# A change to a kernel

A Trainium2 kernel in raw Bass. Each change is traced through the code before it is run; then its result is given, and at the end why.

## The inputs

From the reference program:

~~~python
kernel_name = 'mk_adj_resnorm_d4_adj_128_c7d676'
~~~

The reference program's inputs, by name, type and shape:

~~~text
x: float32 [2708, 128]
adj: float32 [2708, 2708]
L0_gnn_W: float32 [128, 128]
L0_gnn_a: float32 [256, 1]
L1_gnn_W: float32 [128, 128]
L1_gnn_b: float32 [128]
L2_gnn_W: float32 [128, 128]
L2_gnn_a: float32 [64]
L3_gnn_msg_w: float32 [128, 256]
L3_gnn_msg_b: float32 [128]
L3_gnn_upd_w: float32 [128, 256]
L3_gnn_upd_b: float32 [128]
L3_gnn_ln_w: float32 [128]
L3_gnn_ln_b: float32 [128]
~~~

## The kernel

This version passes the check below. Parts that the changes do not touch are left out, as marked.

~~~python
from contextlib import ExitStack
import concourse.bass as bass
from concourse import mybir
F32 = mybir.dt.float32
BF16 = mybir.dt.bfloat16
I32 = mybir.dt.int32
U32 = mybir.dt.uint32
ALU = mybir.AluOpType
ACT = mybir.ActivationFunctionType
AX = mybir.AxisListType
P = 128
D = 128
HEADS, HD = 4, 32
# ... lines 14 to 16 left out
BANK = 512
NB = 22
SEGS = 8
SEG = 340
W2 = D + HEADS
# ... lines 22 to 28 stand in the diff
CAP = 3
EDGE = 2 * 64 + 65
GROUPS2 = [(0, 4), (4, 4), (8, 4), (12, 4), (16, 3), (19, 2), (21, 1)]
# ... lines 32 to 37 left out
O1, O2, O3 = 2 * D + 1, D + HEADS, 3 * D
# ... lines 39 to 45 left out
    def __init__(self, eng, sem, per_call=0, always=None):
        self.eng, self.sem, self.per_call, self.always = eng, sem, per_call, always
# ... lines 48 to 51 left out
    def done(self, instruction, apart=False):
        instruction.then_inc(self.sem, 1)
        self.count += 1
        if apart:
            wait_apart(self.eng, self.always, [(self.sem, self.base + self.count)])
        else:
            self.eng.wait_ge(self.sem, self.base + self.count)
def build(nc, x, xT, adj, adjT, w0, w0T, a0, w1T, b1, w2, w2T, a2, wsT, wdT, msg_b, u1T, u2T, upd_b, ln_w, ln_b, out):
    N = x.shape[0]
    LAST = N - P * (NB - 1)
# ... lines 62 to 73 left out
    with ctx:
        def sb(name, shape, dt=F32, life=ctx):
            return life.enter_context(nc.sbuf_tensor(name, shape, dt))
        def sem(name):
            return ctx.enter_context(nc.semaphore(name))
        def flat(buffer, at, n, w):
            return buffer[:, :, :].rearrange("p a b -> p (a b)")[:, at:at + n * w].rearrange("p (n w) -> p n w", w=w)
        def rn(n):
            return P if n < NB - 1 else LAST
        chunks = [(c, min(BANK, N - c)) for c in range(0, N, BANK)]
        CH = len(chunks)
        def blocks_of(c):
            return list(range(4 * c, min(4 * c + 4, NB)))
        def mm(pe, dst, lhsT, rhs, start, stop):
            return pe.matmul(dst, lhsT, rhs, start=start, stop=stop, skip_group_check=True)
        ident, ones = sb("ident", [P, P]), sb("ones", [P, P])
        others, before = sb("others", [P, P]), sb("before", [P, P])
        owned = sb("owned", [P, NB])
        iota = sb("iota", [P, CAP * P])
# ... lines 93 to 99 stand in the diff
        a0_s, a2_s = sb("a0_s", [P, 1]), sb("a2_s", [P, 2 * HEADS])
        w3c, u2T_s = sb("w3c", [P, 3 * D]), sb("u2T_s", [P, D])
        b1_b, b3_b = sb("b1_b", [P, D]), sb("b3_b", [P, 2 * D])
        lnw_b, lnb_b = sb("lnw_b", [P, D]), sb("lnb_b", [P, D])
        wa_sum, thr = sb("wa_sum", [P, 1]), sb("thr", [P, 1])
        flag = sb("flag", [P, 1], I32)
        X = sb("X", [P, NB, D])
# ... lines 107 to 109 left out
        T8, diag = T9[:, :, 0:TOP], T9[:, :, TOP]
# ... lines 111 to 113 left out
        u3 = sb("u3", [P, NB, 4], BF16)
        w3 = sb("w3", [P, NB, 32], BF16)
        zd = sb("zd", [P, NB, 2])
# ... lines 117 to 121 left out
        dinv = sb("dinv", [P, 2, NB])
# ... lines 123 to 137 left out
        ring = sb("ring", [P, RING, N], life=life)
        binT = sb("binT", [P, 2, N], BF16, life=life)
        rows = sb("rows", [P, ROWS, N], life=life)
        xT_s = sb("xT_s", [P, NB * D], life=life)
# ... lines 142 to 148 left out
        j64 = sb("j64", [P, SEGS * 8], life=life)
        look = sb("look", [P, TOP, SEGS * 8], life=life)
        found = sb("found", [P, TOP], life=life)
# ... lines 152 to 158 stand in the diff
        layer2_life = ExitStack()
        G2 = sb("G2", [P, NB, D], life=layer2_life)
        sum2 = sb("sum2", [P, 2, 4, D], life=layer2_life)
# ... lines 162 to 207 left out
        ps = ctx.enter_context(nc.psum_tensor("ps", [P, 8 * BANK], F32))
        def bank(b, at=0, width=BANK):
            return ps[:, b * BANK + at:b * BANK + at + width]
        acc = ps[:, 6 * BANK:6 * BANK + D]
        trn = ps[:, 6 * BANK + D:6 * BANK + 2 * D]
        prj = ps[:, 7 * BANK:8 * BANK]
        list_bank = ps[:, 6 * BANK + BANK // 2:8 * BANK].rearrange("p (k e) -> p k e", e=BANK // 2)
        threes = [(q, min(3, GP - q)) for q in range(0, GP, 3)]
        def yps(g):
            return ps[:, 3 * g * BANK:3 * g * BANK + GP * D].rearrange("p (q d) -> p q d", d=D)
        def p2ps(c, m):
            at, w = (6 + c % 2) * BANK, D + 2 * HEADS
            return ps[:, at:at + m * w].rearrange("p (q w) -> p q w", w=w)
        s_const = sem("s_const")
        s_w, s_x, s_w2, s_diag, s_xl = sem("s_w"), sem("s_x"), sem("s_w2"), sem("s_diag"), sem("s_xl")
        s_ring = [sem(f"s_ring{b}") for b in range(RING)]
        s_rows = [sem(f"s_rows{b}") for b in range(ROWS)]
        s_later = [sem(f"s_later{b}") for b in range(ROWS)]
        s_n2, s_n3, s_out = sem("s_n2"), sem("s_n3"), [sem("s_out_a"), sem("s_out_b")]
# ... lines 227 to 248 stand in the diff
        s_x2T, s_x2, s_x2c, s_p2, s_yT, s_c1 = sem("s_x2T"), sem("s_x2"), sem("s_x2c"), sem("s_p2"), sem("s_yT"), sem("s_c1")
        g_w, g_wa, g_was, g_wac, g_u, g_uc = sem("g_w"), sem("g_wa"), sem("g_was"), sem("g_wac"), sem("g_u"), sem("g_uc")
        g_in = {l: sem(f"g_in_{l}") for l in (1, 0, 2, 3)}
# ... lines 252 to 264 left out
        def layer1_io(sp, r):
            for h in range(2):
                sp.dma_start(own1_all[:, h::2, :],
                             bass.AP(own1.tensor, rows_of(0, h) * O1, [[O1, P], [PAIR * O1, PAIRS], [1, O1]])).then_inc(s_o1a, 16)
# ... lines 269 to 280 left out
        def layer1_act(act, r):
            for at, m in chunks:
                act.activation(g_xT[:, at:at + m], ps[:, at:at + m], ACT.Copy).then_inc(s_yc, 1)
            for g in range(2):
                act.wait_ge(s_mvg, 2 * r + g + 1)
                act.activation(stdg[:, g * GP:(g + 1) * GP], mvg[:, g * GP:(g + 1) * GP, 1], ACT.Sqrt,
                               bias=eps[:, 0:1]).then_inc(s_sg, 1)
# ... lines 288 to 290 left out
                act.activation(x2T[:, :, :], yps(g), ACT.Copy).then_inc(s_x2c, 1)
                for c, (q, m) in enumerate(threes):
                    act.wait_ge(s_p2, 8 * r + 4 * g + c + 1)
                    src = p2ps(c, m)
                    n = g * GP + q
                    act.activation(n2t[:, n:n + m, :], src[:, :, 0:W2], ACT.Copy)
                    act.activation(o2t[:, n:n + m, D:O2], src[:, :, W2:W2 + HEADS], ACT.Copy).then_inc(s_p2c, 1)
        def layer1_pe(pe, r):
            pe.wait_ge(s_yc, len(chunks) * (r + 1))
# ... lines 300 to 367 left out
        def general_sp(sp):
# ... lines 369 to 373 left out
            def last_two(table, src):
                sp.dma_start(table[N - P + OWN[1]:N, :], src[OWN[1]:P, :]).then_inc(g_last, 16)
            def first(n, it, h):
                sp.dma_start(grows[:, 0, 0:N], adj[bass.ds(rows_of(it, h), P), :]).then_inc(g_in[1], 16)
# ... lines 378 to 385 left out
            sp.dma_start(u1_b[:, :], epem[0].rearrange("n a -> (n a)").partition_broadcast(P)).then_inc(g_w, 16)
            sp.dma_start(cols[:, 1, :], epem[1].rearrange("n a -> (n a)").partition_broadcast(P)).then_inc(g_w, 16)
            def turns(n, l, table, w):
                def one(m, at, K):
                    sp.dma_start(G[:, 0:K, 0:w], table[bass.ds(at, K), :].partition_broadcast(P)).then_inc(g_rows[l], 16)
                    apart(sp, (g_prod[l], m + 1))
                every_turn(sp, n, one)
            def layer0(n, it, h):
                start = rows_of(it, h)
                sp.dma_start(grows[:, 0, 0:N], adj[bass.ds(start, P), :]).then_inc(g_in[0], 16)
                sp.dma_start(cols[:, 0, :], adjT[bass.ds(start, P), :]).then_inc(g_in[0], 16)
                sp.dma_start(xo[:, :], x[bass.ds(start, P), :]).then_inc(g_in[0], 16)
# ... lines 398 to 406 left out
            for c in range(HEADS):
                for h in range(2):
                    sp.dma_start(bass.AP(sj[c].tensor, rows_of(0, h), [[1, OWN[h]], [PAIR, PAIRS], [1, 1]]),
                                 n2t[0:OWN[h], h::2, D + c:D + c + 1], allow_slow_non_contiguous=True).then_inc(g_st[2], 16)
                sp.dma_start(sj[c][N - P + OWN[1]:N, :], n2t[OWN[1]:P, NB - 1, D + c:D + c + 1]).then_inc(g_st[2], 16)
            sp.wait_ge(g_st[2], 16 * 3 * HEADS)
            def layer2(n, it, h):
                start = rows_of(it, h)
                sp.dma_start(cols[:, 0, :], adj[bass.ds(start, P), :]).then_inc(g_in[2], 16)
                sp.dma_start(in2[:, :], own2[bass.ds(start, P), :]).then_inc(g_in[2], 16)
                for c in range(HEADS):
                    sp.dma_start(u1_b[:, :], sj[c].rearrange("n a -> (n a)").partition_broadcast(P)).then_inc(g_sj, 16)
# ... lines 419 to 426 left out
            sp.wait_ge(g_st[2], 16 * 3 * HEADS + 32 * NB)
            sp.wait_ge(g_last, 80)
            def layer3(n, it, h):
                start = rows_of(it, h)
                sp.dma_start(grows[:, 0, 0:N], adj[bass.ds(start, P), :]).then_inc(g_in[3], 16)
                sp.dma_start(in3[:, :], own3[bass.ds(start, P), :]).then_inc(g_in[3], 16)
# ... lines 433 to 439 left out
        def general_act(act):
            for half, u_of in enumerate((u1_b[:, :], cols[:, 1, :])):
                for c, (at, m) in enumerate(chunks):
                    act.wait_ge(g_u, CH * half + c + 1)
                    act.activation(u_of[:, at:at + m], ps[:, at:at + m], ACT.Copy).then_inc(g_uc, 1)
            def layer0(n, it, h):
                act.wait_ge(g_dve[0], step(n, DVE0, "scores"))
                act.activation(grows[:, 1, 0:N], grows[:, 1, 0:N], ACT.Exp, bias=gnmx[:, 0:1], accum_out=Z[:, 0:1]).then_inc(g_act[0], 1)
                act.wait_ge(g_dve[0], step(n, DVE0, "stats"))
                act.activation(gstd[:, 1:2], dsum[:, :], ACT.Sqrt)
                act.activation(gstd[:, 0:1], gmv[:, 1:2], ACT.Sqrt, bias=eps[:, 0:1]).then_inc(g_act[0], 1)
                act.wait_ge(g_pe[0], step(n, PE0, "trn"))
                act.activation(xTb[:, :], trn, ACT.Copy).then_inc(g_act[0], 1)
# ... lines 453 to 455 left out
            def layer2(n, it, h):
# ... lines 457 to 461 left out
                act.activation(gstd[:, 0:1], gmv[:, 1:2], ACT.Sqrt, bias=eps[:, 0:1]).then_inc(g_act[2], 1)
                act.wait_ge(g_pe[2], step(n, PE2, "trn"))
                act.activation(xTb[:, :], trn, ACT.Copy).then_inc(g_act[2], 1)
            every_block(act, layer2)
            def layer3(n, it, h):
# ... lines 467 to 471 left out
                act.activation(xTb[:, :], acc, ACT.Copy).then_inc(g_act[3], 1)
                act.wait_ge(g_dve[3], step(n, DVE3, "nf"))
                act.activation(t2[:, :], t[:, :], ACT.Gelu).then_inc(g_act[3], 1)
                for name in ("stats", "stats2"):
                    act.wait_ge(g_dve[3], step(n, DVE3, name))
                    act.activation(gstd[:, 0:1], gmv[:, 1:2], ACT.Sqrt, bias=eps[:, 0:1]).then_inc(g_act[3], 1)
            every_block(act, layer3)
        def general_pe(pe):
            pe.wait_ge(g_w, 48)
            mm(pe, ps[:, 0:2], w0T_s[:, :], a0g[:, :], True, True).then_inc(g_wa, 1)
            pe.wait_ge(g_wac, 2)
            for half in range(2):
                for c, (at, m) in enumerate(chunks):
                    if half:
                        pe.wait_ge(g_uc, c + 1)
                    mm(pe, ps[:, at:at + m], wag[:, half, :], g_xT[:, at:at + m], True, True).then_inc(g_u, 1)
# ... lines 488 to 499 left out
            def layer0(n, it, h):
# ... lines 501 to 503 left out
                pe.transpose(trn, o1[:, 0:D], ident[:, :]).then_inc(g_pe[0], 1)
                pe.wait_ge(g_act[0], step(n, ACT0, "xTb"))
                mm(pe, prj[:, 0:D], xTb[:, :], w1T_s[:, :], True, True).then_inc(g_pe[0], 1)
# ... lines 507 to 512 left out
            def layer2(n, it, h):
                pe.wait_ge(g_dve[2], head_step(n, HEADS - 1, 3))
                sums(n, 2, False)
                pe.wait_ge(g_dve[2], step(n, DVE2, "normal"))
                pe.transpose(trn, o3[:, 0:D], ident[:, :]).then_inc(g_pe[2], 1)
                pe.wait_ge(g_act[2], step(n, ACT2, "xTb"))
                mm(pe, prj[:, 0:3 * D], xTb[:, :], w3c[:, :], True, True).then_inc(g_pe[2], 1)
            every_block(pe, layer2)
            def layer3(n, it, h):
# ... lines 522 to 524 left out
                mm(pe, prj[:, 0:D], xTb[:, :], u2T_s[:, :], True, True).then_inc(g_pe[3], 1)
            every_block(pe, layer3)
        def general_dve(dve):
            dve.wait_ge(g_wa, 1)
            dve.memset(zero[:, :], 0.0).then_inc(g_was, 1)
            dve.tensor_copy(wa1[:, :], ps[:, 0:2]).then_inc(g_was, 1)
            dve.wait_ge(g_was, 2)
            for half in range(2):
                dve.tensor_scalar(wag[:, half, :], ones[:, :], wa1[:, half:half + 1], None, ALU.mult).then_inc(g_wac, 1)
# ... lines 534 to 596 left out
            dve.wait_ge(g_st[2], 16 * 3 * HEADS)
            d2 = Steps(dve, g_dve[2], DVE2["table"], s_const)
            def layer2(n, it, h):
# ... lines 600 to 604 left out
                for c in range(HEADS):
                    dve.wait_ge(g_sj, n * (16 * HEADS) + 16 * (c + 1))
# ... lines 607 to 626 left out
                dve.wait_ge(g_st[2], n * 32 + (16 * 3 * HEADS + 32))
# ... lines 628 to 659 left out
        def in_first(j):
            return 16 * (j // RING + 1)
# ... lines 662 to 673 left out
        def own_columns(n):
            return slice(n * P, n * P + rn(n))
# ... lines 676 to 683 left out
        def _(sp):
# ... lines 685 to 687 left out
            sp.dma_start(xT_s[:, 0:N], xT).then_inc(s_x, 16)
            def load_ring(j):
                sp.dma_start(ring[0:rn(j), j % RING, :], adjT[j * P:j * P + rn(j), :]).then_inc(s_ring[j % RING], 16)
            def load_rows(n):
                if n >= ROWS:
                    sp.wait_ge(v_row, n - ROWS + 1)
                sp.dma_start(rows[0:rn(n), n % ROWS, :], adj[n * P:n * P + rn(n), :]).then_inc(s_rows[n % ROWS], 16)
# ... lines 695 to 715 stand in the diff
                sp.wait_ge(p_l1, j - RING + 1)
                sp.wait_ge(c_neg, j - RING + 1)
                load_ring(j)
            for c in range(CH):
                blocks = blocks_of(c)
                sp.wait_ge(c_pr, c + 1)
                full = [n for n in blocks if n < NB - 1]
                sp.dma_start(bass.AP(near2f.tensor, blocks[0] * P * D, [[D, P], [P * D, len(full)], [1, D]]),
                             hwu[:, blocks[0]:blocks[0] + len(full), 0:D]).then_inc(s_n2, 16)
                if NB - 1 in blocks:
                    sp.dma_start(near2f[P * (NB - 1):N, :], hwu[0:LAST, NB - 1, 0:D]).then_inc(s_n2, 16)
            for g, (first, count) in enumerate(GROUPS2):
                sp.wait_ge(c_d, g + 1)
                if first < NB - 1:
                    sp.dma_start(bass.AP(near3.tensor, first * P * D, [[D, P], [P * D, count], [1, D]]),
                                 pd3[:, first:first + count, 0:D]).then_inc(s_n3, 16)
                else:
                    sp.dma_start(near3[P * (NB - 1):N, :], pd3[0:LAST, NB - 1, 0:D]).then_inc(s_n3, 16)
# ... lines 734 to 741 left out
        @block.gpsimd
        def _(pool):
            pool.memset(ident[:, :], 0.0).then_inc(k_set, 1)
# ... lines 745 to 751 stand in the diff
                      allow_small_or_imprecise_dtypes=True).then_inc(k_set, 1)
            pool.iota(offs[:, :], pattern=[[SEG, SEGS], [0, 8]], base=0, channel_multiplier=0,
                      allow_small_or_imprecise_dtypes=True).then_inc(k_set, 1)
            pool.iota(ecol[:, :], pattern=[[P, CAP]], base=1, channel_multiplier=1,
                      allow_small_or_imprecise_dtypes=True).then_inc(k_set, 1)
            pool.iota(rowid[:, :], pattern=[[P, NB]], base=0, channel_multiplier=1,
                      allow_small_or_imprecise_dtypes=True).then_inc(k_set, 1)
            pool.wait_ge(v_set, 1)
            pool.iota(edges[:, 0:NB:2, EDGE - 1], pattern=[[0, NG3]], base=0, channel_multiplier=1,
# ... lines 761 to 767 stand in the diff
                               pattern=[[-1, P]], channel_multiplier=1).then_inc(k_set, 1)
            pool.affine_select(out=before[:, :], in_=before[:, :], compare_op=ALU.is_gt, fill=0.0, base=0,
                               pattern=[[1, P]], channel_multiplier=-1).then_inc(k_set, 1)
            for h, blocks in ((0, owned[:, 0:NB:2]), (1, owned[:, 1:NB - 1:2])):
                pool.affine_select(out=blocks, in_=blocks, compare_op=ALU.is_gt, fill=0.0, base=OWN[h],
                                   pattern=[[0, PAIRS - h]], channel_multiplier=-1).then_inc(k_set, 1)
            def all_begun(so_far):
                if so_far:
                    pool.wait_ge(o_g, so_far)
# ... lines 777 to 789 stand in the diff
                    pool.wait_ge(v_pos, n + 1)
                elif n + ROWS < NB:
                    pool.wait_ge(v_row, n + 1)
                    pool.dma_start(rows[0:rn(n + ROWS), n % ROWS, :],
                                   adj[(n + ROWS) * P:(n + ROWS) * P + rn(n + ROWS), :]).then_inc(s_later[n % ROWS], 16)
                    pool.wait_ge(v_pos, n + 1)
                else:
                    pool.wait_ge(v_pos, n + 1)
                lk = Steps(pool, o_look)
# ... lines 799 to 807 left out
                pool.tensor_copy(IX[0:r, n, :], found[0:r, :]).then_inc(o_ix, 1)
# ... lines 809 to 827 left out
                    all_begun(NB + (2 * TOP + CAP) * g + CAP + TOP * (n % 2))
                    for k in range(TOP):
                        gather(G3[0:rn(n), n % QUEUE3, k, :], near3[:, :], IX[0:rn(n), n, k:k + 1], s_g[n % QUEUE3])
# ... lines 831 to 846 stand in the diff
                m, r = (3, P) if g < 7 else (1, LAST)
# ... lines 848 to 866 stand in the diff
            act.wait_ge(s_xl, 32)
            def scale_hw(p):
                j = NB - 1 - p
                act.activation(hwu[0:rn(j), j, 0:D], hwu[0:rn(j), j, 0:D], ACT.Copy, scale=wts[0:rn(j), 0, j:j + 1]).then_inc(c_hws, 1)
            def sign0(p):
                j = NB - 1 - p
                act.wait_ge(s_ring[j % RING], in_layer0(j))
                if p >= 2:
                    act.wait_ge(p_z, p - 1)
                act.activation(binT[0:rn(j), p % 2, :], ring[0:rn(j), j % RING, :], ACT.Sign).then_inc(c_sg, 1)
# ... lines 877 to 882 left out
            def acc_copy(past, c, func):
# ... lines 884 to 887 left out
                act.activation(accT[:, c % 2, 0:m], ps[:, at:at + m], func).then_inc(c_acc, 1)
            def deviations(past, c):
                b = blocks_of(c)
                act.wait_ge(v_mv, past + c + 1)
                act.activation(std[:, b[0]:b[-1] + 1], mv[:, b[0]:b[-1] + 1, 1], ACT.Sqrt, bias=eps[:, 0:1]).then_inc(c_std, 1)
            def normal(past, c):
                act.wait_ge(v_nm, past + c + 1)
                for q, n in enumerate(blocks_of(c)):
                    last = act.activation(X[0:rn(n), n, :], tt[0:rn(n), c % 2, q, :], ACT.Identity, bias=nmr[0:rn(n), n:n + 1],
                                          scale=rstd[0:rn(n), n:n + 1])
                last.then_inc(c_x, 1)
            def transposed_copy(past, c, free, per_chunk):
# ... lines 900 to 902 left out
                m = chunks[c][1]
                act.activation(xcT[:, c % 2, 0:m], bank(c, 0, m), ACT.Copy).then_inc(c_xT, 1)
            def projected1(c):
# ... lines 906 to 912 stand in the diff
                    act.wait_ge(p_z, NB)
                    act.activation(zsb[:, 0, :], bank(6), ACT.Copy).then_inc(c_zs, 1)
# ... lines 915 to 921 stand in the diff
                    projected1(s - 4)
                if 0 <= s - 2 < CH:
                    deviations(0, s - 2)
                    normal(0, s - 2)
# ... lines 926 to 931 stand in the diff
                act.activation(binT[0:rn(j), j % 2, :], ring[0:rn(j), j % RING, :], ACT.Relu, scale=-1.0,
                               accum_out=negs[0:rn(j), j:j + 1]).then_inc(c_neg, 1)
            def projected2(c):
# ... lines 935 to 937 left out
                last = act.activation(hwu[:, full[0]:full[-1] + 1, 0:D],
                                      bank(6 + c % 2, 0, len(full) * D).rearrange("p (q w) -> p q w", w=D), ACT.Copy)
                if NB - 1 in b:
                    last = act.activation(hwu[0:LAST, NB - 1, 0:D], bank(6 + c % 2, len(full) * D, D)[0:LAST, :], ACT.Copy)
# ... lines 942 to 952 left out
            def deviations2(g):
# ... lines 954 to 956 left out
                act.activation(std[:, b], mv[:, b, 1], ACT.Sqrt, bias=eps[:, 0:1]).then_inc(c_std, 1)
            deviations2(0)
            for g, (first, count) in enumerate(GROUPS2):
# ... lines 960 to 962 left out
                act.activation(x3T[:, :, :].rearrange("p n d -> p (n d)")[:, first * P:first * P + m], bank(2 + g % 2, 0, m),
                               ACT.Copy).then_inc(c_xT, 1)
# ... lines 965 to 967 left out
                act.activation(pd3[0:r, b, 0:D], bank(g % 2, 0, count * D)[0:r, :].rearrange("p (q w) -> p q w", w=D),
                               ACT.Copy).then_inc(c_d, 1)
# ... lines 970 to 978 left out
            def aggregated(g):
# ... lines 980 to 982 left out
                act.activation(aggS[:, g % 2, 0:P + rn(2 * g + 1)], bank(5, 0, P + rn(2 * g + 1)), ACT.Copy).then_inc(c_aggS, 1)
# ... lines 984 to 988 left out
            def deviations3(g):
                for k in range(2):
                    act.wait_ge(v_mv, 2 * CH + len(GROUPS2) + 2 * g + k + 1)
                    act.activation(std[:, 2 * g:2 * g + 2], mv[:, 2 * g:2 * g + 2, 1], ACT.Sqrt, bias=eps[:, 0:1]).then_inc(c_std, 1)
# ... lines 993 to 1005 left out
        def _(pe):
            pe.wait_ge(s_w, 16 * 3)
            mm(pe, bank(6, 0, 1), w0T_s[:, :], a0_s[:, :], True, True).then_inc(p_wa, 1)
            pe.wait_ge(v_wa, 1)
            pe.wait_ge(s_x, 16)
            for g in range(8):
                if g >= 2:
                    pe.wait_ge(c_hw, g - 1)
# ... lines 1014 to 1039 stand in the diff
            mm(pe, bank(7, P, 2), ones[0:2, :], gm[0:2, 0:2], True, True).then_inc(p_gm, 1)
            def share0(j, c):
                at, m = chunks[c]
                return mm(pe, ps[:, at:at + m], hwu[0:rn(j), j, 0:D], ring[0:rn(j), j % RING, at:at + m], j == NB - 1, j == 0)
            def weight_sums(p):
                j = NB - 1 - p
                pe.wait_ge(c_sg, NB + p + 1)
                for c, (at, m) in enumerate(chunks):
                    to, b = quarter(c)
                    last = mm(pe, bank(b, 0, m)[to, :], w3[0:rn(j), j, :], binT[0:rn(j), p % 2, at:at + m], p == 0, p == NB - 1)
                last.then_inc(p_z, 1)
            issued = 0
            for p in range(MAIN0):
                j = NB - 1 - p
                pe.wait_ge(c_hws, p + 1)
                pe.wait_ge(s_ring[j % RING], in_layer0(j))
# ... lines 1056 to 1058 left out
                if p == 0:
                    pe.wait_ge(v_w3, 1)
# ... lines 1061 to 1063 left out
            def tail0(c):
                for j in range(TAIL - 1, -1, -1):
                    if c == 0:
                        pe.wait_ge(c_hws, NB - j)
                        pe.wait_ge(s_ring[j % RING], in_layer0(j))
# ... lines 1069 to 1094 left out
            def shares1_until(k):
                pe.wait_ge(c_hw1, k + 1)
# ... lines 1097 to 1103 left out
            for s in range(SLOTS):
                if s < CH:
                    tail0(s)
# ... lines 1107 to 1116 stand in the diff
                        q = 2 if b < 2 else 1
                        last = mm(pe, bank(7, 16, 8).rearrange("p (q b) -> p b q", b=4)[:, b, 0:q], zsb[0:64, 1, b * P:(b + 1) * P],
                                  selz[0:64, 0:q], True, True)
                    last.then_inc(p_sum, 1)
# ... lines 1121 to 1125 left out
                    project1(s - 3)
                if 0 <= s - 4 < CH - 1:
                    shares1_until(s - 4)
# ... lines 1129 to 1134 stand in the diff
            def tail1(c):
                for j in range(MAIN1, NB):
                    if c == 0:
                        pe.wait_ge(s_ring[j % RING], in_layer1(j))
                    last = share1(j, c)
                last.then_inc(p_tail, 1)
            def project2(c):
# ... lines 1142 to 1144 left out
                for q, n in enumerate(blocks_of(c)):
                    last = mm(pe, bank(6 + c % 2, q * D, D)[0:rn(n), :], xcT[:, c % 2, q * P:q * P + rn(n)], w2c[:, 0:D], True, True)
# ... lines 1147 to 1159 left out
            mm(pe, bank(7, NB, NB), ones[:, :], rank[:, 1, :], True, True).then_inc(p_rank, 1)
# ... lines 1161 to 1221 left out
            def aggregate(n):
                r = rn(n)
                pe.wait_ge(v_agg, n + 1)
                mm(pe, bank(5, n % 2 * P, r), agg[0:r, n % 2, :], ident[0:r, 0:r], False, n % 2 == 1).then_inc(p_agg, 1)
# ... lines 1226 to 1254 left out
            mm(pe, prj[:, 0:1], ones[:, :], bads[:, :], True, True).then_inc(s_bad, 1)
# ... lines 1256 to 1259 left out
        def _(dve):
            few = Steps(dve, v_few)
            dve.memset(a2_s[:, :], 0.0)
            dve.memset(ones[:, :], 1.0)
# ... lines 1264 to 1267 left out
            dve.memset(selz[:, :], 0.0)
            dve.memset(zsb[:, :, :], 0.0)
            dve.memset(w3[:, :, :], 0.0)
            dve.memset(u3[:, :, 3], 1.0)
            dve.memset(hwu[:, NB - 1, :], 0.0)
            dve.memset(negs[:, :], 0.0)
            dve.memset(cnt[:, :], 0.0)
            dve.memset(mv[:, :, :], 0.0)
            dve.memset(bad[:, :], 0.0)
            dve.memset(zd[:, NB - 1, :], 0.0)
            dve.memset(dinv[:, :, :], 0.0).then_inc(v_set, 1)
            dve.wait_ge(v_set, 1)
            for q in range(4):
                dve.memset(selz[32 * q:32 * q + 32, q:q + 1], 1.0)
            dve.memset(T8[:, NB - 1, 0:1], 1.0).then_inc(v_set, 1)
# ... lines 1283 to 1291 stand in the diff
            few.done(dve.tensor_copy(u3[:, :, 1], uf[:, 0, :]))
            few.done(dve.tensor_tensor(uf[:, 1, :], uf[:, 0, :], u3[:, :, 1], ALU.subtract))
            dve.tensor_copy(u3[:, :, 2], uf[:, 1, :]).then_inc(v_u3, 1)
# ... lines 1295 to 1299 left out
            def extract_segment(n, s):
                if s == 0:
# ... lines 1302 to 1305 left out
                    own = rows[0:rn(n), n % ROWS, own_columns(n)]
# ... lines 1307 to 1310 left out
            def extract_rest(n):
                r = rn(n)
                V, places8 = V64[0:r, n % 2, :], pos8[0:r, n % 2, :]
                places_of(n, SEGS - 1).then_inc(v_row, 1)
# ... lines 1315 to 1320 stand in the diff
                dve.tensor_copy(posf[0:r, n, :], places8).then_inc(v_pos, 1)
            def extract(first, last):
                for piece in range(first, last):
# ... lines 1324 to 1330 left out
            dve.wait_ge(p_w2a, 1)
            dve.tensor_copy(w2c[:, D:D + 2 * HEADS], bank(7, 0, 2 * HEADS)).then_inc(v_w2a, 1)
            dve.tensor_reduce(wa_sum[:, :], bank(7, 0, 2 * HEADS), AX.X, ALU.add, apply_absolute_value=True).then_inc(v_w2a, 1)
# ... lines 1334 to 1347 stand in the diff
            dve.wait_ge(p_gm, 1)
            dve.tensor_reduce(gm[0:2, 2:3], bank(7, 0, P)[0:2, :], AX.X, ALU.max).then_inc(v_e, 1)
            dve.wait_ge(v_e, 2)
            dve.tensor_scalar(gm[0:2, 0:2], ident[0:2, 0:2], gm[0:2, 2:3], None, ALU.mult).then_inc(v_e, 1)
            dve.wait_ge(p_gm, 2)
            dve.tensor_scalar(nmx0[:, :], bank(7, P, 1), -1.0, None, ALU.mult).then_inc(v_e, 1)
            dve.tensor_copy(gsum[:, :], bank(7, P, 2))
            dve.wait_ge(c_w, 1)
            few.done(dve.tensor_copy(w3[:, :, 0], wts[:, 0, :]))
            few.done(dve.tensor_tensor(wts[:, 1, :], wts[:, 0, :], w3[:, :, 0], ALU.subtract))
            few.done(dve.tensor_copy(w3[:, :, 1], wts[:, 1, :]))
            few.done(dve.tensor_tensor(wts[:, 2, :], wts[:, 1, :], w3[:, :, 1], ALU.subtract))
# ... lines 1360 to 1368 stand in the diff
                few.done(last)
                for q, n in enumerate(blocks_of(c)):
                    last = dve.bn_aggr(mv[0:rn(n), n, :], st6[0:rn(n), q, :])
                last.then_inc(v_mv, 1)
            def scales(past, c):
                b = slice(blocks_of(c)[0], blocks_of(c)[-1] + 1)
                dve.wait_ge(c_std, past + c + 1)
                few.done(dve.reciprocal(rstd[:, b], std[:, b]))
                dve.scalar_tensor_tensor(out=nmr[:, b], in0=mv[:, b, 0], scalar=-1.0, in1=rstd[:, b], op0=ALU.mult,
# ... lines 1378 to 1384 stand in the diff
                dve.wait_ge(p_t, c + 1)
                if c >= 2:
                    dve.wait_ge(c_x, c - 1)
                for q, n in enumerate(blocks_of(c)):
                    r = rn(n)
                    last = dve.scalar_tensor_tensor(out=tt[0:r, c % 2, q, :], in0=bank(c, q * D, D)[0:r, :], scalar=rz0[0:r, 1, n:n + 1],
                                                    in1=X[0:r, n, :], op0=ALU.mult, op1=ALU.add)
                few.done(last)
                stats(c)
                scales(0, c)
# ... lines 1395 to 1404 stand in the diff
                if c >= 2:
                    dve.wait_ge(c_x, CH + c - 1)
                for q, n in enumerate(blocks_of(c)):
                    r = rn(n)
                    last = dve.scalar_tensor_tensor(out=tt[0:r, c % 2, q, :], in0=bank(c, q * D, D)[0:r, :], scalar=dinv[0:r, 1, n:n + 1],
                                                    in1=X[0:r, n, :], op0=ALU.mult, op1=ALU.add)
# ... lines 1411 to 1413 left out
            dve.wait_ge(v_pos, NB)
            past8 = edges[:, :, SEGS * 8:2 * SEGS * 8]
            few.done(dve.tensor_scalar(more[:, 0, :, :], past8, 0.0, None, ALU.is_gt))
            few.done(dve.tensor_tensor_scan(more[:, 1, :, :].rearrange("p n k -> p (n k)"),
                                           ones[:, 0:1].broadcast_to([P, NB * SEGS * 8]),
# ... lines 1419 to 1422 left out
            dve.wait_ge(s_diag, 32)
            dve.wait_ge(o_ix, NB)
# ... lines 1425 to 1500 left out
            def update(g):
                b = slice(2 * g, 2 * g + 2)
                dve.wait_ge(c_h, g + 1)
                dve.tensor_tensor(t3[:, :, :], hh[:, :, :], X[:, b, :], ALU.add).then_inc(v_h, 1)
# ... lines 1505 to 1519 left out
            def checks():
# ... lines 1521 to 1537 left out
                dve.tensor_reduce(bads[:, :], bad[:, :], AX.X, ALU.add).then_inc(s_bad, 1)
# ... lines 1539 to 1554 left out
            def aggregate(n):
# ... lines 1556 to 1560 left out
                dve.tensor_reduce(agg[0:r, n % 2, :], at.rearrange("p k d -> p d k"), AX.X, ALU.add).then_inc(v_agg, 1)
# ... lines 1562 to 1594 left out
    D = a["x"].shape[1]
# ... lines 1596 to 1614 left out
~~~

## The check

Each version is built for the chip and then run in the instruction-level simulator with its race detector on. The run must end, and the outputs must be finite and agree with the reference within bounds. A version can fail by a data race, a semaphore race, a deadlock, NaN or inf, wrong values, a read of memory that it has not written, or a refusal by the build. The simulator fills memory that was never written with NaN and refuses most reads of bytes that still belong to an earlier tile.

## Change 1, to the kernel above

~~~diff
--- before.py
+++ after.py
@@ -22,7 +22,8 @@
 RING = 8
 ROWS = 2
 EARLY = 4
-AHEAD = 13
+AHEAD = 15
+LATE = 13
 TAIL = 7
 TAIL1 = 6
 TOP = 8
@@ -93,7 +94,7 @@
         places = sb("places", [P, SEGS * 8])
         offs = sb("offs", [P, SEGS * 8])
         ecol = sb("ecol", [P, CAP])
-        sel, selz = sb("sel", [4, 2]), sb("selz", [P, 4])
+        selz = sb("selz", [P, 4])
         eps = sb("eps", [P, 1])
         w0T_s, w0a, w1T_s = sb("w0T_s", [P, D]), sb("w0a", [P, D + 1]), sb("w1T_s", [P, D])
         w2c = sb("w2c", [P, D + 2 * HEADS])
@@ -152,7 +153,6 @@
         life.close()
         hw1 = xT_s[:, :].rearrange("p (n d) -> p n d", d=D)
         w2T_s = accT[:, 0, 0:D]
-        S = X[:, :, :].rearrange("p n d -> p (n d)")
         life = ExitStack()
         pd3 = sb("pd3", [P, NB, 2 * D], life=life)
         x3T = sb("x3T", [P, NB, P], life=life)
@@ -227,22 +227,22 @@
         s_g = [sem(f"s_g{b}") for b in range(8)]
         s_go = [sem("s_go_a"), sem("s_go_b")]
         k_set = sem("k_set")
-        (p_wa, p_hw, p_e, p_eT, p_ecol, p_gm, p_w2a) = (sem("p_wa"), sem("p_hw"), sem("p_e"), sem("p_eT"), sem("p_ecol"),
+        (p_wa, p_hw, p_e, p_ecol, p_gm, p_w2a) = (sem("p_wa"), sem("p_hw"), sem("p_e"), sem("p_ecol"),
                                                               sem("p_gm"), sem("p_w2a"))
         p_l0, p_z, p_sum, p_hw1, p_l1 = sem("p_l0"), sem("p_z"), sem("p_sum"), sem("p_hw1"), sem("p_l1")
         p_tail, p_t, p_xT, p_pr = sem("p_tail"), sem("p_t"), sem("p_xT"), sem("p_pr")
         p_rank, p_list, p_d = sem("p_rank"), sem("p_list"), sem("p_d")
         p_agg, p_opre, p_sums, p_nf = sem("p_agg"), sem("p_opre"), sem("p_sums"), sem("p_nf")
-        c_hw, c_sg, c_eT, c_w, c_hws, c_zs = sem("c_hw"), sem("c_sg"), sem("c_eT"), sem("c_w"), sem("c_hws"), sem("c_zs")
+        c_hw, c_sg, c_w, c_hws, c_zs = sem("c_hw"), sem("c_sg"), sem("c_w"), sem("c_hws"), sem("c_zs")
         c_acc, c_std, c_x, c_xT, c_hw1, c_pr = sem("c_acc"), sem("c_std"), sem("c_x"), sem("c_xT"), sem("c_hw1"), sem("c_pr")
         c_neg, c_dinv, c_d = sem("c_neg"), sem("c_dinv"), sem("c_d")
         c_msg, c_msgo, c_aggS, c_h = sem("c_msg"), sem("c_msgo"), sem("c_aggS"), sem("c_h")
-        v_few, v_set, v_wa, v_u3, v_w2a, v_eT, v_e, v_w3 = (sem("v_few"), sem("v_set"), sem("v_wa"), sem("v_u3"), sem("v_w2a"),
-                                                            sem("v_eT"), sem("v_e"), sem("v_w3"))
+        v_few, v_set, v_wa, v_u3, v_w2a, v_e, v_w3 = (sem("v_few"), sem("v_set"), sem("v_wa"), sem("v_u3"), sem("v_w2a"),
+                                                      sem("v_e"), sem("v_w3"))
         v_max, v_row, v_pos, v_rs, v_mv, v_nm = sem("v_max"), sem("v_row"), sem("v_pos"), sem("v_rs"), sem("v_mv"), sem("v_nm")
         v_rank, v_M, v_list, v_A, v_win, v_x3 = sem("v_rank"), sem("v_M"), sem("v_list"), sem("v_A"), sem("v_win"), sem("v_x3")
         v_h, v_out, v_s, v_pre, v_agg = sem("v_h"), sem("v_out"), sem("v_s"), sem("v_pre"), sem("v_agg")
-        o_S, o_look, o_ix, o_g = sem("o_S"), sem("o_look"), sem("o_ix"), sem("o_g")
+        o_look, o_ix, o_g = sem("o_look"), sem("o_ix"), sem("o_g")
         s_bad, s_flag = sem("s_bad"), sem("s_flag")
         s_o1a, s_p2c, s_st2, s_st2o, s_yc, s_mvg, s_sg = (sem("s_o1a"), sem("s_p2c"), sem("s_st2"), sem("s_st2o"), sem("s_yc"),
                                                           sem("s_mvg"), sem("s_sg"))
@@ -695,21 +695,21 @@
             for j in range(NB):
                 if j >= RING:
                     sp.wait_ge(c_sg, j - RING + 1)
-                    sp.wait_ge(o_S, j - RING + 2)
                 load_ring(j)
                 if j in (1, 4, 9, 13):
                     load_rows((1, 4, 9, 13).index(j))
-                if j == RING - 1:
+                if j == NB - 8:
                     sp.wait_ge(c_hw, 8)
                     sp.dma_start(bass.AP(near0.tensor, 0, [[D, P], [P * D, NB - 1], [1, D]]), hwu[:, 0:NB - 1, 0:D]).then_inc(s_xl, 16)
                     sp.dma_start(near0[P * (NB - 1):N, :], hwu[0:LAST, NB - 1, 0:D]).then_inc(s_xl, 16)
+            sp.dma_start(diag[:, 0:NB - 1], bass.AP(adj.tensor, 0, [[N + 1, P], [P * (N + 1), NB - 1], [1, 1]]),
+                         allow_slow_non_contiguous=True).then_inc(s_diag, 16)
+            sp.dma_start(diag[0:LAST, NB - 1:NB], bass.AP(adj.tensor, P * (NB - 1) * (N + 1), [[N + 1, LAST], [1, 1]]),
+                         allow_slow_non_contiguous=True).then_inc(s_diag, 16)
             for p in range(NB - RING):
                 sp.wait_ge(p_l0, p + 1)
                 sp.wait_ge(c_sg, NB + p + 1)
-                if p < RING:
-                    sp.wait_ge(o_S, NB - RING + p + 2)
                 load_ring(NB - RING - 1 - p)
-            sp.wait_ge(p_sum, 1)
             sp.dma_start(X[:, 0:NB - 1, :], bass.AP(x.tensor, 0, [[D, P], [P * D, NB - 1], [1, D]])).then_inc(s_xl, 16)
             sp.dma_start(X[0:LAST, NB - 1, :], x[P * (NB - 1):N, :]).then_inc(s_xl, 16)
             for j in range(RING, NB):
@@ -745,7 +745,6 @@
             pool.memset(others[:, :], 1.0).then_inc(k_set, 1)
             pool.memset(before[:, :], 1.0).then_inc(k_set, 1)
             pool.memset(owned[:, :], 1.0).then_inc(k_set, 1)
-            pool.memset(S, 0.0).then_inc(k_set, 1)
             pool.iota(iota[:, :], pattern=[[1, CAP * P]], base=0, channel_multiplier=0,
                       allow_small_or_imprecise_dtypes=True).then_inc(k_set, 1)
             pool.iota(places[:, :], pattern=[[1, SEGS * 8]], base=0, channel_multiplier=0,
@@ -761,7 +760,7 @@
                       allow_small_or_imprecise_dtypes=True).then_inc(k_set, 1)
             pool.iota(edges[:, 1:NB:2, EDGE - 1], pattern=[[0, NG3]], base=P, channel_multiplier=1,
                       allow_small_or_imprecise_dtypes=True).then_inc(k_set, 1)
-            pool.wait_ge(k_set, 12)
+            pool.wait_ge(k_set, 11)
             pool.affine_select(out=others[:, :], in_=others[:, :], compare_op=ALU.not_equal, fill=0.0, base=0,
                                pattern=[[-1, P]], channel_multiplier=1).then_inc(k_set, 1)
             pool.affine_select(out=ident[:, :], in_=ident[:, :], compare_op=ALU.not_equal, fill=1.0, base=0,
@@ -777,13 +776,17 @@
             def gather(dst, table, index, signal):
                 pool.indirect_dma_start(out=dst, out_offset=None, in_=table,
                                         in_offset=bass.IndirectOffsetOnAxis(ap=index, axis=0), engine_sem=o_g).then_inc(signal, 16)
-            half = NB - RING
-            pool.memset(found[:, :], 0.0).then_inc(o_S, 1)
-            for k in range(NB):
-                j = k if k < half else NB - 1 - (k - half)
-                pool.wait_ge(s_ring[j % RING], in_first(j))
-                pool.wait_ge(o_S, k + 1)
-                pool.tensor_tensor(S[0:rn(j), 0:N], S[0:rn(j), 0:N], ring[0:rn(j), j % RING, :], ALU.add).then_inc(o_S, 1)
+            for dst, src in [(w2c[:, 0:D], w2), (w2T_s, w2T), (w1T_s[:, :], w1T), (w3c[:, 0:D], wdT),
+                             (w3c[:, D:2 * D], wsT), (w3c[:, 2 * D:3 * D], u1T), (u2T_s[:, :], u2T),
+                             (b1_b[:, :], b1.partition_broadcast(P)), (b3_b[:, 0:D], msg_b.partition_broadcast(P)),
+                             (b3_b[:, D:2 * D], upd_b.partition_broadcast(P)),
+                             (lnw_b[:, :], ln_w.partition_broadcast(P)), (lnb_b[:, :], ln_b.partition_broadcast(P))]:
+                pool.dma_start(dst, src).then_inc(s_w2, 16)
+            for c in range(2):
+                for g in range(HEADS):
+                    pool.dma_start(a2_s[HD * g:HD * g + HD, HEADS * c + g:HEADS * c + g + 1],
+                                   a2[HD * c:HD * c + HD].rearrange("(d a) -> d a", a=1)).then_inc(s_w2, 16)
+            pool.memset(found[:, :], 0.0)
             for n in range(NB):
                 r = rn(n)
                 if n + ROWS < EARLY:
@@ -831,16 +834,6 @@
         @block.scalar
         def _(act):
             act.wait_ge(v_set, 1)
-            for dst, src in [(w1T_s[:, :], w1T), (w2c[:, 0:D], w2), (w2T_s, w2T), (w3c[:, 0:D], wdT),
-                             (w3c[:, D:2 * D], wsT), (w3c[:, 2 * D:3 * D], u1T), (u2T_s[:, :], u2T),
-                             (b1_b[:, :], b1.partition_broadcast(P)), (b3_b[:, 0:D], msg_b.partition_broadcast(P)),
-                             (b3_b[:, D:2 * D], upd_b.partition_broadcast(P)),
-                             (lnw_b[:, :], ln_w.partition_broadcast(P)), (lnb_b[:, :], ln_b.partition_broadcast(P))]:
-                act.dma_start(dst, src).then_inc(s_w2, 16)
-            for c in range(2):
-                for g in range(HEADS):
-                    act.dma_start(a2_s[HD * g:HD * g + HD, HEADS * c + g:HEADS * c + g + 1],
-                                  a2[HD * c:HD * c + HD].rearrange("(d a) -> d a", a=1)).then_inc(s_w2, 16)
             for g in range(8):
                 act.wait_ge(p_hw, g + 1)
                 n = 3 * g
@@ -848,19 +841,10 @@
                 act.activation(hwu[0:r, n:n + m, 0:D + 1], bank(6 + g % 2, 0, m * (D + 1))[0:r, :].rearrange("p (q w) -> p q w", w=D + 1),
                                ACT.Copy).then_inc(c_hw, 1)
             for j in range(NB):
-                if j == 2:
-                    act.dma_start(diag[:, 0:NB - 1], bass.AP(adj.tensor, 0, [[N + 1, P], [P * (N + 1), NB - 1], [1, 1]]),
-                                  allow_slow_non_contiguous=True).then_inc(s_diag, 16)
-                    act.dma_start(diag[0:LAST, NB - 1:NB], bass.AP(adj.tensor, P * (NB - 1) * (N + 1), [[N + 1, LAST], [1, 1]]),
-                                  allow_slow_non_contiguous=True).then_inc(s_diag, 16)
                 act.wait_ge(s_ring[j % RING], in_first(j))
                 if j >= 2:
                     act.wait_ge(p_e, j - 1)
                 act.activation(binT[0:rn(j), j % 2, :], ring[0:rn(j), j % RING, :], ACT.Sign).then_inc(c_sg, 1)
-            for c in range(0, CH, 2):
-                at, m = chunks[c]
-                act.wait_ge(p_eT, c + 1)
-                act.activation(xT_s[0:4, at:at + m], ps[0:4, at:at + m], ACT.Copy).then_inc(c_eT, 1)
             act.wait_ge(v_e, 4)
             act.activation(wts[:, 0, :], ee[:, 0, :], ACT.Exp, bias=nmx0[:, 0:1]).then_inc(c_w, 1)
             act.wait_ge(c_w, 1)
@@ -906,7 +890,16 @@
                 act.wait_ge(p_hw1, c + 1)
                 act.wait_ge(v_rs, 2)
                 for q, n in enumerate(blocks_of(c)):
-                    last = act.activation(hw1[0:rn(n), n, :], bank(c, q * D, D)[0:rn(n), :], ACT.Copy, scale=dinv[0:rn(n), 1, n:n + 1])
+                    scale = dinv[0:rn(n), 1, n:n + 1] if n < AHEAD else 1.0
+                    last = act.activation(hw1[0:rn(n), n, :], bank(c, q * D, D)[0:rn(n), :], ACT.Copy, scale=scale)
+                last.then_inc(c_hw1, 1)
+            def scaled_late():
+                act.wait_ge(v_rs, 3)
+                act.activation(dinv[:, 0, AHEAD:NB], dinv[:, 0, AHEAD:NB], ACT.Sqrt, bias=ones[:, 0:1]).then_inc(c_dinv, 1)
+                act.wait_ge(v_rs, 4)
+                act.wait_ge(c_hw1, CH)
+                for n in range(AHEAD, NB):
+                    last = act.activation(hw1[0:rn(n), n, :], hw1[0:rn(n), n, :], ACT.Copy, scale=dinv[0:rn(n), 1, n:n + 1])
                 last.then_inc(c_hw1, 1)
             for s in range(SLOTS):
                 if s == 0:
@@ -915,7 +908,7 @@
                     act.activation(zsb[0:32, 1, :], bank(7)[0:32, :], ACT.Copy).then_inc(c_zs, 1)
                     act.activation(zsb[32:64, 1, 0:chunks[5][1]], bank(7, 0, chunks[5][1])[32:64, :], ACT.Copy).then_inc(c_zs, 1)
                     act.wait_ge(v_rs, 1)
-                    act.activation(dinv[:, 0, :], dinv[:, 0, :], ACT.Sqrt, bias=ones[:, 0:1]).then_inc(c_dinv, 1)
+                    act.activation(dinv[:, 0, 0:AHEAD], dinv[:, 0, 0:AHEAD], ACT.Sqrt, bias=ones[:, 0:1]).then_inc(c_dinv, 1)
                 if 0 <= s - 3 < CH:
                     transposed_copy(0, s - 3, p_hw1, 1)
                 if 0 <= s - 4 < CH:
@@ -926,6 +919,8 @@
                 if s < CH:
                     acc_copy(0, s, ACT.Copy)
             for j in range(NB):
+                if j == LATE:
+                    scaled_late()
                 act.wait_ge(s_ring[j % RING], in_layer1(j))
                 if j >= 2:
                     act.wait_ge(c_neg, j - 1)
@@ -1014,26 +1009,21 @@
                 for q, n in enumerate(range(3 * g, min(3 * g + 3, NB))):
                     last = mm(pe, bank(6 + g % 2, q * (D + 1), D + 1)[0:rn(n), :], xT_s[:, own_columns(n)], w0a[:, :], True, True)
                 last.then_inc(p_hw, 1)
+            pe.wait_ge(v_set, 1)
+            zeros = w3[:, 0:4, :].rearrange("p n w -> p (n w)")
+            mm(pe, bank(0, 0, 4 * NB), zeros, zeros[:, 0:4 * NB], True, False)
             pe.wait_ge(v_u3, 1)
             for j in range(NB):
                 pe.wait_ge(c_sg, j + 1)
-                for c, (at, m) in enumerate(chunks):
-                    last = mm(pe, ps[0:4, at:at + m], u3[0:rn(j), j, :], binT[0:rn(j), j % 2, at:at + m], j == 0, j == NB - 1)
-                    if j == NB - 1:
-                        last.then_inc(p_eT, 1)
-                if j < NB - 1:
-                    last.then_inc(p_e, 1)
+                for i in range(NB):
+                    last = mm(pe, bank(0, 4 * i, 4)[0:rn(i), :], binT[0:rn(j), j % 2, i * P:i * P + rn(i)], u3[0:rn(j), j, :], False, j == NB - 1)
+                last.then_inc(p_e if j < NB - 1 else p_ecol, 1)
                 if j == 8:
                     pe.wait_ge(s_w2, 16 * 20)
                     mm(pe, bank(7, 0, 2 * HEADS), w2T_s, a2_s[:, :], True, True).then_inc(p_w2a, 1)
                     pe.wait_ge(v_w2a, 2)
                     mm(pe, bank(7, 8, 1), ones[:, :], wa_sum[:, :], True, True).then_inc(p_w2a, 1)
-            pe.wait_ge(c_eT, CH // 2)
-            pe.wait_ge(v_eT, CH // 2)
-            for n in range(NB):
-                last = mm(pe, bank(6, 2 * n, 2)[0:rn(n), :], xT_s[0:4, own_columns(n)], sel[:, :], True, True)
-            last.then_inc(p_ecol, 1)
-            pe.wait_ge(k_set, 17)
+            pe.wait_ge(k_set, 16)
             pe.wait_ge(v_e, 1)
             mm(pe, bank(7, 0, P)[0:2, :], emx[:, :], ident[:, :], True, True).then_inc(p_gm, 1)
             pe.wait_ge(v_e, 3)
@@ -1107,10 +1097,6 @@
                 if s == 0:
                     assert issued == NB
                     pe.wait_ge(c_zs, 3)
-                    pe.wait_ge(o_S, NB + 1)
-                    for n in range(NB):
-                        last = mm(pe, bank(6, n, 1)[0:rn(n), :], S[:, own_columns(n)], ones[:, 0:1], True, True)
-                    last.then_inc(p_sum, 1)
                     for b in range(4):
                         mm(pe, bank(7, 0, 16).rearrange("p (q b) -> p b q", b=4)[:, b, :], zsb[:, 0, b * P:(b + 1) * P], selz[:, :],
                            True, True)
@@ -1129,6 +1115,8 @@
             shares1_until(CH - 1)
             for j in range(RING, MAIN1):
                 pe.wait_ge(s_ring[j % RING], in_layer1(j))
+                if j == AHEAD:
+                    pe.wait_ge(c_hw1, CH + 1)
                 for c in range(CH):
                     last = share1(j, c)
                 last.then_inc(p_l1, 1)
@@ -1283,9 +1271,7 @@
             dve.wait_ge(p_wa, 1)
             dve.wait_ge(s_w, 48)
             dve.tensor_copy(w0a[:, D:D + 1], bank(6, 0, 1)).then_inc(v_wa, 1)
-            dve.wait_ge(k_set, 17)
-            dve.tensor_reduce(sel[:, 0:1], ident[0:4, 0:3], AX.X, ALU.add)
-            dve.tensor_copy(sel[:, 1:2], ident[0:4, 3:4])
+            dve.wait_ge(k_set, 16)
             dve.wait_ge(c_hw, 8)
             few.done(dve.tensor_copy(u3[:, :, 0], hwu[:, :, D]))
             few.done(dve.tensor_tensor(uf[:, 0, :], hwu[:, :, D], u3[:, :, 0], ALU.subtract))
@@ -1315,6 +1301,7 @@
                 few.done(dve.max(T8[0:r, n, :], V))
                 dve.scalar_tensor_tensor(out=j64[0:r, :], in0=V, scalar=0.0, in1=ones[0:r, 0:SEGS * 8], op0=ALU.is_gt, op1=ALU.mult,
                                          accum_out=cnt[0:r, n:n + 1])
+                dve.tensor_reduce(dinv[0:r, 0, n:n + 1], V, AX.X, ALU.add)
                 few.done(dve.max_index(places8, T8[0:r, n, :], V))
                 dve.match_replace(edges[0:r, n, SEGS * 8:2 * SEGS * 8], T8[0:r, n, :], V, 0.0)
                 dve.tensor_tensor(edges[0:r, n, 0:SEGS * 8], I64[0:r, n % 2, :], offs[0:r, :], ALU.add)
@@ -1334,14 +1321,13 @@
             dve.wait_ge(p_w2a, 2)
             dve.tensor_scalar(thr[:, :], bank(7, 8, 1), 24 * HD ** -0.5 * 1e-9, 5e-7, ALU.mult, ALU.add)
             extract(BLOCK, EARLY * BLOCK)
-            for c in range(1, CH, 2):
-                at, m = chunks[c]
-                dve.wait_ge(p_eT, c + 1)
-                dve.tensor_copy(xT_s[0:4, at:at + m], ps[0:4, at:at + m]).then_inc(v_eT, 1)
             dve.wait_ge(p_ecol, 1)
-            dve.tensor_copy(zd[:, 0:NB - 1, :], bank(6, 0, 2 * (NB - 1)).rearrange("p (n w) -> p n w", w=2))
-            few.done(dve.tensor_copy(zd[:, NB - 1, 0:1], bank(6, 0, 1)))
-            few.done(dve.tensor_copy(zd[0:LAST, NB - 1, :], bank(6, 2 * (NB - 1), 2)[0:LAST, :]))
+            quads = bank(0, 0, 4 * NB).rearrange("p (n w) -> p n w", w=4)
+            dve.tensor_reduce(zd[:, 0:NB - 1, 0], quads[:, 0:NB - 1, 0:3], AX.X, ALU.add)
+            few.done(dve.tensor_reduce(zd[:, NB - 1:NB, 0], quads[:, 0:1, 0:3], AX.X, ALU.add))
+            dve.tensor_copy(zd[:, 0:NB - 1, 1], quads[:, 0:NB - 1, 3])
+            dve.tensor_copy(zd[0:LAST, NB - 1, 1:2], quads[0:LAST, NB - 1, 3:4])
+            few.done(dve.tensor_reduce(zd[0:LAST, NB - 1:NB, 0], quads[0:LAST, NB - 1:NB, 0:3], AX.X, ALU.add))
             few.done(dve.scalar_tensor_tensor(out=ee[:, 0, :], in0=zd[:, :, 0], scalar=SLOPE, in1=zd[:, :, 0], op0=ALU.mult, op1=ALU.max))
             few.done(dve.tensor_scalar(ee[:, 1, :], ee[:, 0, :], -1.0, None, ALU.mult))
             dve.tensor_reduce(emx[:, :], ee[:, :, :], AX.X, ALU.max).then_inc(v_e, 1)
@@ -1360,9 +1346,14 @@
             dve.tensor_copy(w3[:, :, 2], wts[:, 2, :]).then_inc(v_w3, 1)
             at0 = AHEAD * BLOCK
             extract(EARLY * BLOCK, at0)
-            dve.wait_ge(p_sum, 1)
-            dve.tensor_copy(dinv[:, 0, 0:NB - 1], bank(6, 0, NB - 1))
-            dve.tensor_copy(dinv[0:LAST, 0, NB - 1:NB], bank(6, NB - 1, 1)[0:LAST, :]).then_inc(v_rs, 1)
+            def row_sums(blocks):
+                dve.tensor_tensor(dinv[:, 0, blocks], dinv[:, 0, blocks], diag[:, blocks], ALU.add).then_inc(v_rs, 1)
+            def row_scales(blocks, k):
+                dve.wait_ge(c_dinv, k)
+                dve.reciprocal(dinv[:, 1, blocks], dinv[:, 0, blocks]).then_inc(v_rs, 1)
+            dve.wait_ge(s_diag, 32)
+            dve.wait_ge(v_pos, AHEAD)
+            row_sums(slice(0, AHEAD))
             def stats(c):
                 for q, n in enumerate(blocks_of(c)):
                     last = dve.bn_stats(st6[0:rn(n), q, :], tt[0:rn(n), c % 2, q, :])
@@ -1378,7 +1369,7 @@
                                          op1=ALU.mult).then_inc(v_nm, 1)
             def after_layer0(c):
                 if c == 0:
-                    dve.wait_ge(p_sum, 2)
+                    dve.wait_ge(p_sum, 1)
                     few.done(dve.tensor_scalar(rz0[:, 0, :], bank(7, 0, NB), 1e-30, None, ALU.max))
                     few.done(dve.reciprocal(rz0[:, 1, :], rz0[:, 0, :]))
                     dve.wait_ge(s_xl, 64)
@@ -1395,10 +1386,12 @@
             for c in range(CH):
                 after_layer0(c)
                 if c == 0:
-                    dve.wait_ge(c_dinv, 1)
-                    dve.reciprocal(dinv[:, 1, :], dinv[:, 0, :]).then_inc(v_rs, 1)
+                    row_scales(slice(0, AHEAD), 1)
                 extract(at0 + 3 * c, at0 + 3 * c + 3)
             extract(at0 + 3 * CH, NB * BLOCK)
+            dve.wait_ge(v_pos, NB)
+            row_sums(slice(AHEAD, NB))
+            row_scales(slice(AHEAD, NB), 2)
             def after_layer1(c):
                 dve.wait_ge(p_t, CH + c + 1)
                 dve.wait_ge(c_x, CH)
~~~

### Trace

1. The hunks, in order.
 - Constants: `AHEAD` 13 to 15, new `LATE = 13`.
 - `sel` dropped. The alias `S` of `X` dropped.
 - Semaphores `p_eT`, `c_eT`, `v_eT`, `o_S` dropped.
 - SP: `o_S` and `p_sum` waits gone. near0 stores move to j = 14, and the `diag` loads come from ACT's queue to SP's.
 - Pool: `memset(S)` and the S sums removed. `k_set` wait becomes 11. Twenty weight DMAs arrive on `s_w2`. `found` memset has no increment.
 - ACT: DMAs and the `xT_s[0:4]` copies removed. `projected1` scales only n < 15. `scaled_late` is new.
 - PE: zero matmul into bank 0, 4-column products into bank 0, S products removed, wait `c_hw1` CH+1 at j = 15.
 - DVE: `k_set` 16, row sums from `V` plus `diag`, `zd` from bank 0, `v_rs` in four steps.

2. `k_set`. Remaining memsets are ident, others, before, owned: 4. Iotas: iota, places, offs, ecol, rowid, two edges: 7. The sum is 11, matching `pool.wait_ge(k_set, 11)`. Affine selects: three plus two for `owned`, so 16. Both waits of 16 are met.

3. Weight DMAs. Twelve plus 2 × 4 is 20, and PE waits `s_w2, 16 * 20`. Does the `a2_s` DMA race its memset? Pool has passed `pool.wait_ge(v_set, 1)`, which sits on a later DVE memset, so it is ordered. `w2T_s` is read by PE at j = 8 after the full count. Closed.

4. Ring. Each slot in the first pass is now read by ACT's Sign alone. SP at j = 8 waits `c_sg` 1, and at j = 21 waits 14. In the second pass p = 0 waits `p_l0` 1 and `c_sg` 23 and loads j = 13 into slot 5, where j = 21 was. The order holds without `o_S`.

5. `s_xl`. Could an X load stand in for a near0 store in ACT's wait for 32? X loads follow `p_l0` 14, which needs `c_hws`, which needs `s_xl` 32. Only near0 can supply the first 32. Closed by `act.wait_ge(s_xl, 32)`.

6. SP progress. At j = 13 `load_rows` with n = 3 waits `v_row` 2. DVE extracts block 1 after `p_w2a` 2, which PE gives at j = 8 once Sign 8 is done and the weights have landed. Ring 8 was loaded before. No cycle.

7. Bank 0. The zero matmul takes `w3[:, 0:4, :]` flattened to [128, 128], and 88 of its columns, with start True. `w3` was cleared before `v_set` 1. It sets bits over 88 columns on all four quadrants. Later products have start False, so they add, as the Trainium skill's PSUM page states for set bits. For j = 0, i = 0 the output is 128 by 4. `chunks[5]` with 22 blocks makes the last block partial, so i = 21 writes `[0:LAST]`, with contraction over `rn(j)` rows. Both operands are bf16. The result is the transpose of the old four-row product.
 `p_e` reaches 21, ACT needs at most 20, and `p_ecol` is incremented once. Bank 0 is rewritten by `share0` only after `c_hws`, which comes after `v_e` 4 and hence after DVE's reads.

8. `zd`. Columns 0:3 are reduced into column 0, and column 3 is the count. The last block's padding takes block 0's values, and `few.done` precedes the overwrite of `[0:LAST]`. Padding of column 1 keeps its memset zero. Shapes are [P, 1, 3] to [P, 1] and [LAST, 1] to [LAST, 1]. Each instruction has one PSUM input. Closed.

9. `v_rs`, `c_dinv`. DVE: sums 0:15 gives 1, ACT's sqrt gives `c_dinv` 1, reciprocal gives 2, late sums 3, `c_dinv` 2, reciprocal 4. ACT's waits are 1, 2, 3, 4 in that order. ACT stops at j = 13 for DVE's last extraction, and the printed lines show no dependence of that extraction on layer 1. PE runs to j = 14 on blocks below 15. At j = 15 it waits `c_hw1` 7, which `scaled_late` supplies as its one increment after CH = 6. Blocks 16 to 21 come later in `tail1`. No cycle.

10. Row sums. Does the sum of 64 values equal the row sum? `zd` column 1 counts nonzeros and `cnt` counts kept ones; their comparison is in the left-out `checks`. Masking of the own diagonal and a clear of `diag[LAST:P, NB - 1]` also lie in left-out lines, so neither carries the verdict. `dinv` itself is cleared before `v_set`. `diag` loads by SP follow `c_sg`, hence `v_set`.

11. `found`. The memset carries no increment. Its successors are Pool writes of the same partitions within `Steps(pool, o_look)`, whose exact lines are left out. Nothing printed shows a conflict.

12. `p_sum` falls to one increment. DVE waits 1 and the SP wait has gone. Bank 7 is written after `c_zs` 3. Consistent.

13. What else did `memset(S)` do? `S` was `X[:, :, :].rearrange("p n d -> p (n d)")`, so `pool.memset(S, 0.0)` gave every byte of `X` its first value. Its removal leaves as printed writers `X[:, 0:NB - 1, :]` by DMA, `X[0:LAST, NB - 1, :]` by DMA, and `normal`, which writes `X[0:rn(n), n, :]`. None reaches `X[LAST:P, NB - 1, :]`.

14. Does anything read those bytes? `after_layer0` and `after_layer1` read `X[0:r, n, :]`, which is safe. `update(g)` has `b = slice(2 * g, 2 * g + 2)` and `dve.tensor_tensor(t3[:, :, :], hh[:, :, :], X[:, b, :], ALU.add)`. For g = 0 it reads blocks 0 and 1 in full. For g = 5, blocks 10 and 11. For g = 10, blocks 20 and 21 over all 128 partitions, padding of block 21 included. That is memory whose only printed writer was the removed memset.

15. Could a left-out line fill it? DVE's opening memsets run before any printed wait on Pool, so an `X` memset there would have raced with Pool's in the passing version. That makes one there unlikely. The layer 2 lines that produce `X` for the third layer are left out. `GROUPS2` puts block 21 alone as (21, 1), and the printed `pd3[0:r, b, 0:D]` with `near3` stores of `0:LAST` point to row-limited writes. A full-partition write there would hide the fault.

16. Weighing. Semaphore counts, ring order, bank 0 and the late scaling all close. The one open access is the last `update`, reading the padding of block 21 in `X`, certain on every schedule unless an unprinted layer 2 line writes it. The simulator holds NaN there, and the first failure forecast is a read of never-written memory. A NaN report is the near alternative. No ordering fault comes earlier.

Verdict before the run: it reads memory that it has not written, or goes out of bounds (chance of passing: 34 in 100).

### Result

The version read memory that it had not written, or went out of bounds.

~~~text
RuntimeError: Attempt to read data for sbuf tensor X (id: 32) accessed memory that's partially uninitialized
~~~

## Trying a fix

Steps 13 to 16 found this. The message's `X` is the tensor whose rows `LAST:P` of block `NB - 1` lost their first value with `pool.memset(S, 0.0)`. The last `update` likely reads them. The id 32 names the same tensor. One clear before `v_set` restores them.

~~~diff
--- before.py
+++ after.py
@@ -1259,4 +1259,5 @@
             dve.memset(u3[:, :, 3], 1.0)
             dve.memset(hwu[:, NB - 1, :], 0.0)
+            dve.memset(X[:, NB - 1, :], 0.0)
             dve.memset(negs[:, :], 0.0)
             dve.memset(cnt[:, :], 0.0)
~~~

The clear gives every partition of block 21 a first value. The `X` loads follow through `c_sg`, whose ACT producer waits for `v_set`, and DVE itself waits for `v_set`. No count or space total changes. The remaining risk is a fault that the stopped run did not show, in the left-out third layer or `checks`, such as a row sum or diagonal masked differently than supposed. Chance of passing: 86 in 100.

The patched version passed the check.

The pass confirms that clearing block 21 of `X` is enough for the check; the patched version was not run on a chip. The patch cures the fault: it restores first values for the padding rows, keeps all of the change, and adds no wait. Its clear also covers rows below `LAST`, which the DMA later overwrites. The memset was not the only printed writer of the padding rows: the removed adds into `S[0:rn(j), 0:N]` also wrote all 128 partitions for each full block j, which in block 21 of `X` reaches the first `LAST` columns. That `update` is the reader remains likely, since other readers of `X` may stand in left-out lines.

## Why change 1 failed

The rule that decides the case is that a version can fail by a read of memory that it has not written; it comes from the stated check. Before the change, Pool's clear through `S` gave every byte of `X` a value, so a read over all 128 partitions was safe although the loads and `normal` stop at row `LAST`.

On a chip the leftover rows would be added into the padding rows of `t3`. The printed output paths that show a row bound stop at `LAST`, but the lines that consume `t3` are left out, so whether a chip's output would suffer is unclear (not run).

The trace in hindsight. The forecast was right. Steps 13 and 14 decided it. Step 14 is false where it calls the removed memset the only printed writer of those bytes: the removed adds into `S` wrote part of them too. Both are gone after the change, so the finding stands. The result settles the doubt of steps 15 and 16 about an unprinted writer: some read met unwritten bytes of `X`, and the one-block memset was enough to pass. Step 3 holds: two memsets raise `v_set`, and the first, on `dinv`, meets the wait of 1 and comes later than the `a2_s` memset; the step left unsaid that it relies on one engine finishing its memsets in program order. In step 7, the partial last block follows from the 2708 rows of `x`: `LAST` is 2708 - 128 × 21 = 20. Steps 10, 11 and 15 rested partly on left-out lines; step 15's inference was a guess. These counts hold: `k_set` 11 and 16, `s_w2` 20 DMAs, `c_hw1` 7.

To carry over. When a change removes a buffer's alias together with a memset through it, list every byte the memset covered and find another writer before each read of them, checking the padding rows of a partial last block first.
